# A change to a kernel

A Trainium2 kernel in raw Bass. Each change is traced through the code before it is run; then its result is given, and at the end why.

## The inputs

The reference program's inputs, by name, type and shape:

~~~text
x: float32 [4, 512, 256]
ctx_1024: float32 [4, 1024, 256]
mask_BxSxS2_bf1: bool [4, 512, 1024]
L0_xattn_w_sim: float32 [768]
L0_xattn_b_sim: float32 [1]
L0_xattn_W_qv: float32 [1024, 256]
L0_xattn_b_qv: float32 [256]
L0_ffn_gate_w: float32 [12, 256]
L0_ffn_expert_bias: float32 [12]
L0_ffn_w1: float32 [8, 512, 256]
L0_ffn_w2: float32 [8, 256, 512]
L1_xattn_Wq: float32 [256, 256]
L1_xattn_Wkv: float32 [256, 512]
L1_xattn_Wo: float32 [256, 256]
L1_ffn_Wg: float32 [256, 8]
L1_ffn_alpha: float32 [8]
L1_ffn_ln_w: float32 [8, 256]
L1_ffn_ln_b: float32 [8, 256]
L1_ffn_fc1_w: float32 [8, 256, 1024]
L1_ffn_fc1_b: float32 [8, 1024]
L1_ffn_fc2_w: float32 [8, 1024, 256]
L1_ffn_fc2_b: float32 [8, 256]
~~~

## The kernel

This version passes the check below. Parts that the changes do not touch are left out, as marked.

~~~python
from collections import namedtuple
from contextlib import ExitStack
import numpy as np
import concourse.bass as bass
from concourse import mybir
F32 = mybir.dt.float32
BF16 = mybir.dt.bfloat16
F32R = mybir.dt.float32r
I32 = mybir.dt.int32
U8 = mybir.dt.uint8
ALU = mybir.AluOpType
ACT = mybir.ActivationFunctionType
AX = mybir.AxisListType
ds = bass.ds
P = 128
B, S, D = 4, 512, 256
M = 1024
T = B * S // P
TB = S // P
KD = D // P
JC = M // P
H, HD = 4, 64
# ... lines 23 to 28 left out
LANES = 3
# ... lines 30 to 91 left out
def attention0(nc, m, dram):
    with ExitStack() as ctx:
        sem = lambda n: nc.alloc_semaphore(name="a_" + n)
        sb = lambda n, s, d=F32: ctx.enter_context(nc.sbuf_tensor("a_" + n, s, d))
        ps = lambda n, s: ctx.enter_context(nc.psum_tensor("a_" + n, s, F32))
        enc = [sb(f"enc{q}", [P, TB, D]) for q in range(3)]
        u_hi, u_lo = ([sb(f"u_{p}{q}", [P, KD, S], F32R) for q in range(2)] for p in ("hi", "lo"))
        ct_hi, ct_lo = ([sb(f"ct_{p}{q}", [P, KD, M], F32R) for q in range(2)] for p in ("hi", "lo"))
        cn_hi, cn_lo = ([sb(f"cn_{p}{q}", [P, JC, D], F32R) for q in range(2)] for p in ("hi", "lo"))
        raw = [sb(f"raw{q}", [P, KD * M]) for q in range(2)]
        prob = [sb(f"prob{q}", [P, M]) for q in range(2)]
        pt_hi, pt_lo = (sb(f"pt_{p}", [P, JC, S], F32R) for p in ("hi", "lo"))
# ... lines 104 to 126 left out
        sc = ps("sc", [P, M])
        tp = [ps(f"tp{q}", [P, S]) for q in range(2)]
        av = ps("av", [P, KD * S])
# ... lines 130 to 142 left out
        def bank(b, t):
# ... lines 144 to 148 left out
        with nc.Block() as block:
            @block.sync
            def _(sp):
# ... lines 152 to 184 left out
            def _(pe):
# ... lines 186 to 196 left out
                def scores(b, t):
# ... lines 198 to 205 left out
                    ts = slice(t * P, (t + 1) * P)
# ... lines 207 to 220 left out
                def values(b, pair, part):
                    q = b % 2
                    pe.wait_ge(s["pt_lo"], (b * TB + pair * 2 + 2) * 2)
                    if pair == 0 and part == 0:
                        pe.wait_ge(s["raw_lo"], b * 4 + 4)
                        if b:
                            pe.wait_ge(s["hq_a"], b)
                            pe.wait_ge(s["hq_d"], b)
                    ts = slice(pair * 2 * P, (pair + 1) * 2 * P)
                    js = range(part * (JC // 2), (part + 1) * (JC // 2))
                    for k in range(KD):
                        ks = slice(k * P, (k + 1) * P)
                        mm = three_passes([(cn_hi[q][:, j, ks], cn_lo[q][:, j, ks], pt_hi[:, j, ts], pt_lo[:, j, ts])
                                           for j in js], av[:, k * S + ts.start:k * S + ts.stop], part == 0, part == 1)
                    if pair and part:
                        mm.then_inc(s["av_done"], 1)
                def project(b):
                    def piece(t, first, last, rows):
                        ts = slice(t * P, (t + 1) * P)
                        for n, (lhs, rhs) in enumerate(rows):
                            mm = nc.tensor.matmul(ex[:, t * D:(t + 1) * D], lhs[:, n % KD, ts], rhs[n % KD],
                                                  start=(first and n == 0), stop=(last and n == len(rows) - 1))
                        return mm
                    of_hq = [(hq_t, [wqv[:, KD + k, :] for k in range(KD)])] * KD
                    of_enc = [(enc_t[b % 3], [wenc[:, k, :] for k in range(KD)])] * KD
                    of_prod = [(prod_t, [wqv[:, 2 * KD + k, :] for k in range(KD)])] * KD
                    pe.wait_ge(s["w_in"], 64)
                    pe.wait_ge(s["hc_ready"], b + 1)
                    pe.wait_ge(s["hq_a"], b + 1)
                    pe.wait_ge(s["hq_d"], b + 1)
                    piece(0, True, False, of_hq)
                    pe.wait_ge(s["wenc_ready"], b + 1)
                    piece(0, False, False, of_enc)
                    piece(2, True, False, of_hq + of_enc)
                    pe.wait_ge(s["prod_ready"], b + 1)
                    piece(0, False, True, of_prod)
                    piece(1, True, True, of_hq + of_enc + of_prod).then_inc(s["proj_done"], 1)
                    piece(2, False, True, of_prod)
                    piece(3, True, True, of_hq + of_enc + of_prod).then_inc(s["proj_done"], 1)
# ... lines 260 to 329 left out
            def _(act):
# ... lines 331 to 357 left out
                def high_parts(g):
                    tile = g % TB
                    for half, done in enumerate(("tp_lo", "tp_hi")):
                        act.wait_ge(s[done], g + 1)
                        nc.scalar.activation(pt_hi[:, half * 4:half * 4 + 4, tile * P:(tile + 1) * P],
                                             tp[half][:].rearrange("p (j i) -> p j i", i=P), ACT.Copy).then_inc(s["pt_hi"], 1)
# ... lines 364 to 412 left out
            def _(dve):
# ... lines 414 to 442 left out
                    nc.vector.tensor_reduce(nmax[:, g:g + 1], bank(b, t)[:], AX.X, ALU.max, negate=True).then_inc(s["max_done"], 1)
# ... lines 444 to 447 left out
                def low_parts(g):
                    tile = g % TB
                    for half in range(2):
                        js = slice(half * 4, half * 4 + 4)
                        dve.wait_ge(s["pt_hi"], g * 2 + half + 1)
                        nc.vector.tensor_tensor(pt_lo[:, js, tile * P:(tile + 1) * P], tp[half][:].rearrange("p (j i) -> p j i", i=P),
                                                pt_hi[:, js, tile * P:(tile + 1) * P], ALU.subtract).then_inc(s["pt_lo"], 1)
                def row_maximum(b):
                    dve.wait_ge(s["own_ready"], b * TB + TB)
                    dve.wait_ge(s["max_done"], b * TB + TB)
                    nc.vector.scalar_tensor_tensor(mtot[:], own[:, b * TB:(b + 1) * TB], bsim[:, 0:1],
                                                   nmax[:, b * TB:(b + 1) * TB], ALU.add, ALU.subtract).then_inc(s["mtot_ready"], 1)
                    dve.wait_ge(s["mtot_ready"], b + 1)
                    nc.vector.tensor_reduce(mrow[:], mtot[:], AX.X, ALU.max).then_inc(s["mrow_ready"], 1)
                def add_projection(p):
                    dve.wait_ge(s["bias_added"], p + 1)
                    for half in range(2):
                        dve.wait_ge(s["proj_done"], 2 * p + half + 1)
                        xs = m.x[:, p * TB + 2 * half:p * TB + 2 * half + 2, :]
                        nc.vector.tensor_tensor(xs, xs, ex[:, half * 512:(half + 1) * 512].rearrange("p (t d) -> p t d", d=D),
                                                ALU.add).then_inc(s["x_ready"], 1)
                    if p < B - 1:
                        dve.wait_ge(s["x_ready"], 2 * p + 2)
# ... lines 471 to 511 left out
                for b in range(1, B + 1):
# ... lines 513 to 547 left out
                    dve.wait_ge(s["av_done"], p + 1)
                    nc.vector.tensor_copy(hq_t[:, 1, :], av[:, S:2 * S]).then_inc(s["hq_d"], 1)
# ... lines 550 to 564 left out
            def _(pool):
# ... lines 566 to 568 left out
                def split_low_half(n, hi, lo, half):
                    pool.wait_ge(s["raw_hi"], n * 2 + half + 1)
                    nc.gpsimd.tensor_tensor(parts_of(lo, half), raw_of(n, half), parts_of(hi, half),
                                            ALU.subtract).then_inc(s["raw_lo"], 1)
                def normal(b, t):
                    g = b * TB + t
                    pool.wait_ge(s["inv_done"], g + 1)
                    apart(m, pool)
                    nc.gpsimd.tensor_scalar(prob[t % 2][:], prob[t % 2][:], rinv[:, g:g + 1], 1.0,
                                            ALU.mult, ALU.mult).then_inc(s["prob_ready"], 1)
# ... lines 579 to 610 left out
def attention1(nc, m, dram, e):
    with ExitStack() as ctx:
        sem = lambda n: nc.alloc_semaphore(name=n)
        sb = lambda n, s, d=F32: ctx.enter_context(nc.sbuf_tensor("c_" + n, s, d))
        ps = lambda n, s: ctx.enter_context(nc.psum_tensor("c_" + n, s, F32))
        xn = m.rows
        xn_hi, xn_lo = (sb(f"xn_{p}", [P, KD, S], F32R) for p in ("hi", "lo"))
        ctx_t = m.stage
        ctx_hi, ctx_lo = (a[:, 0:4, :].rearrange("p (k h) j -> p k (h j)", k=KD) for a in (m.split_hi, m.split_lo))
        wkv_hi, wkv_lo = (a[:, 4:6, :] for a in (m.split_hi, m.split_lo))
# ... lines 621 to 632 stand in the diff
        rinv = sb("rinv", [P, 4])
# ... lines 634 to 644 stand in the diff
        tp = [ps(f"tp{q}", [P, S]) for q in range(2)]
        xb = ps("xb", [P, S])
# ... lines 647 to 654 stand in the diff
        def three(a_hi, a_lo, b_hi, b_lo):
            return (a_hi, b_hi), (a_hi, b_lo), (a_lo, b_hi)
        def unit(b, u, side):
            return (b * UP + u) * 2 + side
        def ctx_piece(p):
            half, k = divmod(p, KD)
# ... lines 661 to 672 stand in the diff
        def mask_tile(pool, b, t):
# ... lines 674 to 683 left out
        def sync(sp):
# ... lines 685 to 688 left out
            def out_rows(b):
                sp.wait_ge(s["x_ready"], 2 * b + 2)
                sp.dma_start(dram["out"][b * S:(b + 1) * S, :].rearrange("(t p) d -> p t d", p=P),
# ... lines 692 to 702 stand in the diff
            for half in range(2):
                ts = slice(half * TB // 2, (half + 1) * TB // 2)
                for k in range(2):
                    sp.dma_start(y_of[0][k][:, ts, :], dram["ybuf"][k * ROWS + half * S // 2:k * ROWS + (half + 1) * S // 2, :]
                                 .rearrange("(t p) d -> p t d", p=P)).then_inc(s[f"y0_in{half}"], 16)
            sp.wait_ge(e["x_ready"], T)
# ... lines 709 to 734 left out
        def gpsimd(pool):
            pool.sem_inc(s["ctx_lo"], PIECES)
            def ctx_low(b, p):
                k, hs = ctx_piece(p)
                pool.wait_ge(s["ctx_hi"], b * PIECES + p + 1)
                nc.gpsimd.tensor_tensor(ctx_lo[:, k, hs], ctx_raw(b, p), ctx_hi[:, k, hs], ALU.subtract).then_inc(s["ctx_lo"], 1)
            def normal(b, u):
                for side in range(2):
                    n, w = unit(b, u, side), (2 * u + side) % 4
                    pool.wait_ge(s["inv_done"], n + 1)
                    apart(m, pool)
                    nc.gpsimd.tensor_scalar(prob[w][:], prob[w][:], rinv[:, w:w + 1], 1.0,
# ... lines 747 to 761 stand in the diff
                    pool.wait_ge(s[f"sum_d{b}"], 16)
                nc.gpsimd.dma_start(m.x[:, b * TB:(b + 1) * TB, :], scaled[k], accum_op=ALU.add).then_inc(s[f"sum_d{b}"], 16)
# ... lines 764 to 766 left out
            for b in range(B):
                for u in range(UP):
# ... lines 769 to 779 left out
        def tensor(pe):
            def three_passes(out, parts):
                pairs = [p for part in parts for p in three(*part)]
                for n, (lhs, rhs) in enumerate(pairs):
                    mm = nc.tensor.matmul(out, lhs, rhs, start=(n == 0), stop=(n == len(pairs) - 1))
                return mm
            def turn_x(k, bank):
                for t in range(TB):
                    mm = nc.tensor.transpose(bank[:, t * P:(t + 1) * P], xn[:, t, k * P:(k + 1) * P], ident)
                mm.then_inc(s["xn_tp"], 1)
            def k_proj(c, half, bank):
                cs = slice(c * P, (c + 1) * P)
                hs = slice(half * 512, (half + 1) * 512)
                three_passes(bank, [(wkv_hi[:, k, cs], wkv_lo[:, k, cs], ctx_hi[:, k, hs], ctx_lo[:, k, hs])
                                       for k in range(KD)]).then_inc(s["k_done"], 1)
            def q_proj(c, bank, ahead=False):
                cs = slice(c * P, (c + 1) * P)
                for k in range(KD):
                    if ahead:
                        pe.wait_ge(s["xn_lo"], k + 1)
                    pairs = three(wq_hi[:, k, cs], wq_lo[:, k, cs], xn_hi[:, k, :], xn_lo[:, k, :])
                    for n, (lhs, rhs) in enumerate(pairs):
                        mm = nc.tensor.matmul(bank, lhs, rhs, start=(k == 0 and n == 0), stop=(k == KD - 1 and n == 2))
                mm.then_inc(s["q_done"], 1)
            def v_proj(c, bank):
                for j in range(2):
                    js = slice((c * 2 + j) * P, (c * 2 + j + 1) * P)
                    mm = three_passes(bank[:, j * D:(j + 1) * D],
                                      [(ctx_hi[:, k, js], ctx_lo[:, k, js], wkv_hi[:, k, D:2 * D], wkv_lo[:, k, D:2 * D])
                                       for k in range(KD)])
                mm.then_inc(s["v_done"], 1)
            def scores(b, u):
                hp, t = divmod(u, TB)
                ts = slice(t * P, (t + 1) * P)
                if t == 0:
                    pe.wait_ge(s["k_lo"], (b * KD + hp) * 2 + 2)
                    pe.wait_ge(s["q_lo" if b or u else "q_hi"], b * KD + hp + 1)
                if b or u:
                    pe.wait_ge(s["max_done"], unit(b, u, 0))
                for half in range(2):
                    hs = slice(half * 512, (half + 1) * 512)
                    for n, (qx, kx) in enumerate(three(q_hi, q_lo, k_hi, k_lo)):
                        if b == 0 and u == 0 and n == 2:
                            pe.wait_ge(s["q_lo"], 1)
                        for side in range(2):
                            rows = slice(side * HD, (side + 1) * HD)
                            mm = nc.tensor.matmul(sc[side][:, hs], qx[rows, hp, ts], kx[rows, hp, hs],
                                                  start=(n == 0), stop=(n == 2))
                mm.then_inc(s["qk_done"], 1)
# ... lines 829 to 857 stand in the diff
            pe.wait_ge(e["y_ready"], 2 + NB)
            k_proj(0, 0, xb[:])
            k_proj(0, 1, av[:])
            k_proj(1, 0, sc[0][:, 0:512])
            k_proj(1, 1, sc[0][:, 512:1024])
            v_proj(0, sc[1][:, 0:512])
            v_proj(1, sc[1][:, 512:1024])
            pe.wait_ge(s["k_lo"], 2)
            v_proj(2, av[:])
            v_proj(3, xb[:])
            for _ in range(17):
                nc.tensor.matmul(tp[0][:], ctx_hi[:, 0, 0:P], ctx_hi[:, 0, 0:S], start=True, stop=True)
# ... lines 870 to 887 stand in the diff
                scores(b, 1)
# ... lines 889 to 931 stand in the diff
                    if before:
                        pe.wait_ge(s["x_ready"], b * 2)
# ... lines 934 to 940 stand in the diff
                turn(b, 4, 1)
                scores(b, 6)
                if more:
                    pe.wait_ge(s["xn_lo"], b * KD + 2 * KD)
# ... lines 945 to 951 stand in the diff
                    k_proj(0, 1, xb[:])
                turn(b, 5, 1)
                scores(b, 7)
                if more:
# ... lines 956 to 973 stand in the diff
                nc.scalar.activation(xn[:, t, :], m.x[:, ds(b * TB + t, 1), :].rearrange("p a d -> p (a d)"), ACT.Identity,
                                     scale=m.rstd[:, ds(b * TB + t, 1)], bias=m.nmr[:, ds(b * TB + t, 1)]).then_inc(s["xn_ready"], 1)
# ... lines 976 to 982 stand in the diff
                nc.scalar.activation(xn_hi[:, k, :], bank[:], ACT.Copy).then_inc(s["xn_hi"], 1)
            def k_high(b, c, half, bank):
                act.wait_ge(s["k_done"], (b * KD + c) * 2 + half + 1)
                nc.scalar.activation(k_hi[:, c, half * 512:(half + 1) * 512], bank, ACT.Copy).then_inc(s["k_hi"], 1)
# ... lines 987 to 1018 stand in the diff
                act.wait_ge(s["stat"], steps)
# ... lines 1020 to 1022 left out
            k_high(0, 0, 0, xb[:])
# ... lines 1024 to 1033 stand in the diff
            q_high(0, 0, xb)
            for b in range(B):
# ... lines 1036 to 1067 stand in the diff
                    ctx_high(b + 1, 0)
# ... lines 1069 to 1107 stand in the diff
                dve.wait_ge(s["xn_hi"], b * KD + k + 1)
                nc.vector.tensor_tensor(xn_lo[:, k, :], bank[:], xn_hi[:, k, :], ALU.subtract).then_inc(s["xn_lo"], 1)
            def add_experts(n):
# ... lines 1111 to 1115 left out
                nc.vector.scalar_tensor_tensor(m.x[:, t, :], y_of[0][k][:, t, :], m.g[:, k, t:t + 1], m.x[:, t, :],
# ... lines 1117 to 1123 left out
            def k_low(b, c, half, bank):
                hs = slice(half * 512, (half + 1) * 512)
                dve.wait_ge(s["k_hi"], (b * KD + c) * 2 + half + 1)
                nc.vector.tensor_tensor(k_lo[:, c, hs], bank, k_hi[:, c, hs], ALU.subtract).then_inc(s["k_lo"], 1)
            def q_low(b, c, bank):
# ... lines 1129 to 1139 stand in the diff
                    dve.wait_ge(s["qk_done"], b * UP + u + 1)
                    dve.wait_ge(s["minf_ready"], b * TB + t + 1)
                apart(m, dve)
                nc.vector.tensor_tensor_reduce(out=prob[w][:], in0=sc[side][:], in1=minf[:, t, :], scale=-1.0,
                                               scalar=BIG, op0=ALU.add, op1=ALU.min,
                                               accum_out=nmax[:, w:w + 1]).then_inc(s["max_done"], 1)
            def invert(b, u, side):
# ... lines 1147 to 1166 stand in the diff
                nc.vector.tensor_tensor(xs, xs, bank[:].rearrange("p (t d) -> p t d", d=D),
                                        ALU.add).then_inc(s["x_ready"], 1)
            def new_stats(b):
                dve.wait_ge(s["x_ready"], b * 2 + 2)
                batch_stats(nc, m, b).then_inc(s["x_bn"], 1)
# ... lines 1172 to 1182 stand in the diff
                inverse_std(nc, m, dve, s["stat"], s["sqrt_done"], cols(b, more), steps, roots)
                nc.vector.scalar_tensor_tensor(m.nmr[:, cols(b, more)], m.mean[:, cols(b, more)], -1.0, m.rstd[:, cols(b, more)],
                                               ALU.mult, ALU.mult).then_inc(s["stat"], 1)
            k_low(0, 0, 0, xb[:])
            k_low(0, 0, 1, av[:])
            k_low(0, 1, 0, sc[0][:, 0:512])
# ... lines 1189 to 1206 stand in the diff
            for b in range(B):
                before, more = b > 0, b < B - 1
# ... lines 1209 to 1252 stand in the diff
                    variance(nc, m, dve, s["stat"], cols(1, B - 1), 7)
                both_maxima(b, 4)
                if b == 0:
# ... lines 1256 to 1297 stand in the diff
        return Programs(sync, tensor, scalar, vector, gpsimd, s)
def experts(nc, m, dram, layer):
# ... lines 1300 to 1309 left out
    LAST = slice(T - TB, T)
# ... lines 1311 to 1317 left out
    with ExitStack() as ctx:
        sem = lambda n: nc.alloc_semaphore(name=tag + n)
        sb = lambda n, s, d=F32: ctx.enter_context(nc.sbuf_tensor(tag + n, s, d))
# ... lines 1321 to 1395 left out
        hid_hi, hid_lo = ([sb(f"hid_{p}{q}", [P, FC, P], F32R) for q in range(2)] for p in ("hi", "lo"))
# ... lines 1397 to 1402 left out
        ps = lambda n, s: ctx.enter_context(nc.psum_tensor(tag + n, s, F32))
# ... lines 1404 to 1433 left out
        def sync(sp):
# ... lines 1435 to 1450 left out
            sp.dma_start(dram["rows"][0:T * P, :].rearrange("(t p) d -> p t d", p=P), xn_all).then_inc(s["xn_out"], 16)
# ... lines 1452 to 1526 left out
        def scalar(act):
# ... lines 1528 to 1582 left out
            def step(n, j, turn):
# ... lines 1584 to 1602 left out
                if first:
                    part = split_part(n, j, turn)
# ... lines 1605 to 1610 left out
        def tensor(pe):
# ... lines 1612 to 1634 left out
            def low_parts(n):
                e = pe.value_load(m.ids[0:1, n:n + 1], min_val=0, max_val=E - 1)
                pe.wait_ge(s["w2_hi"], n + 1)
                for c in range(CH):
                    pe.wait_ge(s["w2_lo_act"], (n - PE_LOW[0]) * CH + c + 1)
                    nc.tensor.matmul(low[c % 2][:].rearrange("p a d -> p (a d)"), ident,
                                     w2[:, ds(e, 1), 2 * c:2 * c + 2, 1, :].bitcast(F32), start=True, stop=False)
                    nc.tensor.matmul(low[c % 2][:].rearrange("p a d -> p (a d)"), m.nident[:],
                                     w2[:, ds(e, 1), 2 * c:2 * c + 2, 0, :], start=False, stop=True).then_inc(s["w2_low_ps"], 1)
# ... lines 1644 to 1726 left out
        def vector(dve):
# ... lines 1728 to 1894 left out
            def step(n, j, turn):
# ... lines 1896 to 1901 left out
                if first:
                    part = split_part(n, j, turn)
# ... lines 1904 to 1913 left out
def build(nc, dram):
    m = Mem()
    with ExitStack() as top:
        m.sem = lambda name: top.enter_context(nc.semaphore(name))
        sb = lambda n, s, d=F32: top.enter_context(nc.sbuf_tensor(n, s, d))
# ... lines 1919 to 1935 left out
        with ExitStack() as kept:
# ... lines 1937 to 1941 left out
            with nc.cleanup_on_exit():
                first = experts(nc, m, dram, 0)
                second = attention1(nc, m, dram, first.sems)
                with nc.Block() as block:
                    @block.sync
                    def _(sp):
# ... lines 1948 to 1950 left out
                    def _(pe):
# ... lines 1952 to 1954 left out
                    def _(act):
# ... lines 1956 to 1958 left out
                    def _(dve):
# ... lines 1960 to 1962 left out
                    def _(pool):
# ... lines 1964 to 1973 left out
def kernel(x, ctx_1024, mask_BxSxS2_bf1, L0_xattn_w_sim, L0_xattn_b_sim, L0_xattn_W_qv, L0_xattn_b_qv,
# ... lines 1975 to 2008 left out
    dram = {n: nc.dram_tensor(f"in_{n}", a.shape, mybir.dt.from_np(a.dtype), kind="ExternalInput").ap()
            for n, a in host.items()}
    dram["rows"] = nc.dram_tensor("rows", [(T + LANES) * P, D], F32, kind="Internal").ap()
    dram["ybuf"] = nc.dram_tensor("ybuf", [2 * ROWS, D], F32, kind="Internal").ap()
    dram["gates"] = nc.dram_tensor("gates", [P * 2 * T, 1], F32, kind="Internal").ap()
    dram["out"] = nc.dram_tensor("out_x", [(T + 1) * P, D], F32, kind="ExternalOutput").ap()
# ... lines 2015 to 2017 left out
~~~

## The check

Each version is built for the chip and then run in the instruction-level simulator with its race detector on. The run must end, and the outputs must be finite and agree with the reference within bounds. A version can fail by a data race, a semaphore race, a deadlock, NaN or inf, wrong values, a read of memory that it has not written, or a refusal by the build. The simulator fills memory that was never written with NaN and refuses most reads of bytes that still belong to an earlier tile.

## Change 1, to the kernel above

~~~diff
--- before.py
+++ after.py
@@ -621,12 +621,12 @@
         wq_hi, wq_lo = (a[:, 6, :].rearrange("p (k d) -> p k d", k=KD) for a in (m.split_hi, m.split_lo))
         q_hi, q_lo = (sb(f"q_{p}", [P, KD, S], F32R) for p in ("hi", "lo"))
         k_hi, k_lo = (sb(f"k_{p}", [P, KD, M], F32R) for p in ("hi", "lo"))
-        v2 = sb("v2", [P, JC, H, 2 * HD], F32R)
+        v = sb("v", [P, JC, H, HD])
         prob = [sb(f"prob{q}", [P, M]) for q in range(4)]
-        pt_hi, pt_lo = ([sb(f"pt_{p}{q}", [P, JC, S], F32R) for q in range(2)] for p in ("hi", "lo"))
-        att_part = sb("att_part", [P, S])
+        pt = [sb(f"pt{q}", [P, JC, S]) for q in range(2)]
         att_t = sb("att_t", [P, KD, S])
-        att_odd = sb("att_odd", [P, 2 * P])
+        y_late = [[sb(f"y{b}_{k}", [P, TB, D]) for k in range(2)] for b in (2, 3)]
+        sb("gap", [P, 5504])
         wo = sb("wo", [P, KD, D])
         nmax = sb("nmax", [P, 4])
         rsum = sb("rsum", [P, 4])
@@ -634,11 +634,9 @@
         mask = sb("mask", [P, TB, M], U8)
         minf = sb("minf", [P, TB, M], BF16)
         tiles = lambda a: a.rearrange("p (t d) -> p t d", d=D)
-        halves = lambda a: a.rearrange("p (t h) j -> p t h j", h=KD)
-        by_half = lambda a: a.rearrange("p t (h j) -> p t h j", h=KD)
         att_rows = att_t[:].rearrange("p k s -> p (k s)")
         y_of = [(xn[:], tiles(ctx_t[:])), (tiles(prob[2][:]), tiles(prob[3][:])),
-                *[[halves(tile[:, :, (TB - 1) * P:TB * P].bitcast(F32)) for tile in pair] for pair in (pt_lo, pt_hi)]]
+                *[[tile[:] for tile in pair] for pair in y_late]]
         scaled = (tiles(att_rows), xn[:])
         cols = lambda b, more=1: slice(b * TB, (b + more) * TB)
         sc = [ps(f"sc{q}", [P, M]) for q in range(2)]
@@ -647,8 +645,8 @@
         av = ps("av", [P, S])
         ident = m.const[:, C_IDENT:C_IDENT + P]
         names = ("wo_in y0_in0 y0_in1 y1_in y2_in y3_in x_sum sum_p sum_d1 sum_d2 sum_d3 x_bn stat sqrt_done ctx_in0 ctx_in1 ctx_in2 ctx_in3 mask_in mfin_ready minf_ready ctx_hi ctx_lo xn_ready xn_tp "
-                 "xn_hi xn_lo q_done q_hi q_lo k_done k_hi k_lo v_done v_hi v_lo qk_done max_done exp_done inv_done prob_ready "
-                 "tp_lo tp_hi pt_hi pt_lo av_done att_half att_ready proj_done x_ready").split()
+                 "xn_hi xn_lo q_done q_hi q_lo k_done k_hi k_lo v_done v_in qk_done max_done exp_done inv_done prob_ready "
+                 "tp_lo tp_hi pt_act pt_dve av_done att_ready proj_done x_ready").split()
         s = {n: sem("c_" + n) for n in names}
         UP = 2 * TB
         PIECES = 2 * KD
@@ -661,12 +659,10 @@
             return k, slice(half * 512, (half + 1) * 512)
         def ctx_raw(b, p):
             return ctx_t[:, p % 2 * 512:(p % 2 + 1) * 512]
-        def heads_out(b, hp, pair):
-            if b % 2 and hp == 0 and pair == 0:
-                return att_odd[:]
+        def heads_out(hp, pair):
             return att_t[:, hp, pair * 2 * P:(pair + 1) * 2 * P]
-        def value_part(n):
-            return n // 4, n // 2 % 2, n % 2
+        def pair_cols(pair):
+            return slice(pair * 2 * P, (pair + 1) * 2 * P)
         def load_mask(sp, b):
             sp.dma_start(mask[:], dram["mask"][b * S:(b + 1) * S, :]
                          .rearrange("(t p) j -> p t j", p=P)).then_inc(s["mask_in"], 16)
@@ -692,11 +688,7 @@
                              m.x[:, b * TB:(b + 1) * TB, :]).then_inc(m.out_ready, 16)
             def load_y(b, k):
                 rows = dram["ybuf"][k * ROWS + b * S:k * ROWS + (b + 1) * S, :].rearrange("(t p) d -> p t d", p=P)
-                if b > 1:
-                    for h in range(KD):
-                        sp.dma_start(y_of[b][k][:, :, h, :], rows[:, :, h * P:(h + 1) * P]).then_inc(s[f"y{b}_in"], 16)
-                else:
-                    sp.dma_start(y_of[b][k], rows).then_inc(s[f"y{b}_in"], 16)
+                sp.dma_start(y_of[b][k], rows).then_inc(s[f"y{b}_in"], 16)
             sp.wait_ge(e["xn_out"], 32)
             for q in range(LANES):
                 sp.wait_ge(e["scattered"][q], 16 * (NB // LANES))
@@ -747,15 +739,14 @@
                                             ALU.mult, ALU.mult).then_inc(s["prob_ready"], 1)
             def add_experts(b, k):
                 part = (b - 1) * 2 + k
-                pool.wait_ge(s[f"y{b}_in"], 64 if b > 1 else 32)
+                pool.wait_ge(s[f"y{b}_in"], 32)
                 if b > 1:
                     pool.wait_ge(s[f"sum_d{b - 1}"], 16 * k + 16)
                 elif k:
                     pool.wait_ge(s["xn_tp"], KD)
                 apart(m, pool)
-                cols_of = by_half if b > 1 else lambda rows: rows
                 for t in range(TB):
-                    nc.gpsimd.tensor_scalar(cols_of(scaled[k])[:, t], y_of[b][k][:, t], m.g[:, k, b * TB + t:b * TB + t + 1],
+                    nc.gpsimd.tensor_scalar(scaled[k][:, t], y_of[b][k][:, t], m.g[:, k, b * TB + t:b * TB + t + 1],
                                             1.0, ALU.mult, ALU.mult).then_inc(s["sum_p"], 1)
                 pool.wait_ge(s["sum_p"], (part + 1) * TB)
                 if k:
@@ -829,29 +820,29 @@
             def turn(b, u, side):
                 n = unit(b, u, side)
                 pe.wait_ge(s["prob_ready"], n + 1)
-                for half, done in enumerate(("tp_lo", "tp_hi")):
+                for half, (done, kept) in enumerate((("tp_lo", "pt_act"), ("tp_hi", "pt_dve"))):
                     if n:
-                        pe.wait_ge(s["pt_lo"], n * 2 - 1 + half)
+                        pe.wait_ge(s[kept], n)
                     for j in range(JC // 2):
                         at = half * 512 + j * P
                         mm = nc.tensor.transpose(tp[half][:, j * P:(j + 1) * P], prob[(2 * u + side) % 4][:, at:at + P], ident)
                     mm.then_inc(s[done], 1)
-            def values(b, n):
-                hp, pair, side = value_part(n)
-                pe.wait_ge(s["pt_lo"], unit(b, hp * TB + pair * 2 + 1, side) * 2 + 2)
-                if b * 8 + n:
-                    pe.wait_ge(s["att_ready"], b * 8 + n)
-                ts = slice(pair * 2 * P, (pair + 1) * 2 * P)
-                for part in range(2):
-                    for j in range(JC):
-                        mm = nc.tensor.matmul(av[:, side * 2 * P:(side + 1) * 2 * P], v2[:, j, hp * 2 + side, :],
-                                              (pt_hi, pt_lo)[part][side][:, j, ts],
-                                              start=(part == 0 and j == 0), stop=(part == 1 and j == JC - 1))
+            def values(b, m):
+                hp, pair = divmod(m, 2)
+                n = unit(b, 2 * m + 1, 1) + 1
+                pe.wait_ge(s["pt_act"], n)
+                pe.wait_ge(s["pt_dve"], n)
+                if b * 4 + m >= 2:
+                    pe.wait_ge(s["att_ready"], b * 4 + m - 1)
+                for j in range(JC):
+                    for side in range(2):
+                        mm = nc.tensor.matmul(av[side * HD:(side + 1) * HD, pair_cols(pair)], v[:, j, hp * 2 + side, :],
+                                              pt[side][:, j, pair_cols(pair)], start=(j == 0), stop=(j == JC - 1))
                 mm.then_inc(s["av_done"], 1)
-            def project(b, half, bank):
-                for t in range(2 * half, 2 * half + 2):
+            def project(half, bank):
+                for t in range(2):
                     for k in range(KD):
-                        mm = nc.tensor.matmul(bank[:, (t % 2) * D:(t % 2 + 1) * D], heads_out(b, k, half)[:, (t % 2) * P:(t % 2 + 1) * P],
+                        mm = nc.tensor.matmul(bank[:, t * D:(t + 1) * D], heads_out(k, half)[:, t * P:(t + 1) * P],
                                               wo[:, k, :], start=(k == 0), stop=(k == KD - 1))
                 mm.then_inc(s["proj_done"], 1)
             pe.wait_ge(e["split_lo"], PARTS)
@@ -870,18 +861,17 @@
             pe.wait_ge(s["xn_ready"], TB)
             for k in range(KD):
                 turn_x(k, tp[k])
-            pe.wait_ge(s["v_lo"], 4)
+            pe.wait_ge(s["v_in"], 4)
             q_proj(0, xb[:], ahead=True)
             for b in range(B):
                 before, more = b > 0, b < B - 1
                 if not before:
                     pe.wait_ge(s["k_lo"], 4)
-                    pe.wait_ge(s["v_lo"], 2)
+                    pe.wait_ge(s["v_in"], 2)
                 scores(b, 0)
                 if before:
                     k_proj(1, 0, xb[:])
                     turn(b - 1, 7, 0)
-                    values(b - 1, 5)
                     pe.wait_ge(s["k_lo"], b * 4 + 3)
                     k_proj(1, 1, xb[:])
                     turn(b - 1, 7, 1)
@@ -889,43 +879,40 @@
                 pe.wait_ge(s["k_lo"], b * 4 + 4)
                 q_proj(1, xb[:])
                 if not before:
-                    pe.wait_ge(s["v_lo"], 4)
+                    pe.wait_ge(s["v_in"], 4)
                 turn(b, 0, 0)
                 if before:
-                    values(b - 1, 6)
+                    values(b - 1, 3)
                 turn(b, 0, 1)
-                if before:
-                    values(b - 1, 7)
                 scores(b, 2)
                 if before:
                     pe.wait_ge(s["q_lo"], b * KD + 2)
                     v_proj(0, xb[:])
                 turn(b, 1, 0)
                 if before:
-                    pe.wait_ge(s["v_lo"], b * 4 + 1)
+                    pe.wait_ge(s["v_in"], b * 4 + 1)
                     v_proj(1, xb[:])
                 turn(b, 1, 1)
                 if before:
-                    pe.wait_ge(s["v_lo"], b * 4 + 2)
+                    pe.wait_ge(s["v_in"], b * 4 + 2)
                     v_proj(2, xb[:])
                 scores(b, 3)
                 if before:
-                    pe.wait_ge(s["v_lo"], b * 4 + 3)
+                    pe.wait_ge(s["v_in"], b * 4 + 3)
                     v_proj(3, xb[:])
                 turn(b, 2, 0)
-                pe.wait_ge(s["v_lo"], b * 4 + 4)
+                pe.wait_ge(s["v_in"], b * 4 + 4)
                 values(b, 0)
                 turn(b, 2, 1)
                 scores(b, 4)
                 if before:
                     pe.wait_ge(s["wo_in"], 16)
-                    pe.wait_ge(s["att_ready"], b * 8)
-                    project(b - 1, 0, xb)
+                    pe.wait_ge(s["att_ready"], b * 4)
+                    project(0, xb)
                 turn(b, 3, 0)
-                values(b, 1)
                 if before:
                     pe.wait_ge(s["x_ready"], b * 2 - 1)
-                    project(b - 1, 1, xb)
+                    project(1, xb)
                 turn(b, 3, 1)
                 scores(b, 5)
                 if more:
@@ -934,7 +921,7 @@
                     pe.wait_ge(s["xn_ready"], b * TB + 2 * TB)
                     turn_x(0, xb)
                 turn(b, 4, 0)
-                values(b, 2)
+                values(b, 1)
                 if more:
                     pe.wait_ge(s["xn_lo"], b * KD + KD + 1)
                     turn_x(1, xb)
@@ -945,7 +932,6 @@
                     pe.wait_ge(s["ctx_lo"], b * PIECES + PIECES + 2)
                     k_proj(0, 0, xb[:])
                 turn(b, 5, 0)
-                values(b, 3)
                 if more:
                     pe.wait_ge(s["k_lo"], b * 4 + 5)
                     pe.wait_ge(s["ctx_lo"], b * PIECES + 2 * PIECES)
@@ -956,18 +942,17 @@
                     pe.wait_ge(s["k_lo"], b * 4 + 6)
                     q_proj(0, xb[:])
                 turn(b, 6, 0)
-                values(b, 4)
+                values(b, 2)
                 turn(b, 6, 1)
             turn(B - 1, 7, 0)
-            values(B - 1, 5)
             turn(B - 1, 7, 1)
-            values(B - 1, 6)
-            values(B - 1, 7)
-            pe.wait_ge(s["att_ready"], B * 8)
+            pe.wait_ge(s["att_ready"], B * 4 - 1)
             pe.wait_ge(s["x_ready"], B * 2 - 2)
-            project(B - 1, 0, xb)
-            pe.wait_ge(s["pt_lo"], B * UP * 4)
-            project(B - 1, 1, tp[1])
+            project(0, xb)
+            values(B - 1, 3)
+            pe.wait_ge(s["att_ready"], B * 4)
+            pe.wait_ge(s["pt_dve"], B * UP * 2)
+            project(1, tp[1])
         def scalar(act):
             def x_norm(b, t):
                 act.wait_ge(s["stat"], 15)
@@ -976,7 +961,7 @@
             def ctx_high(b, p):
                 k, hs = ctx_piece(p)
                 act.wait_ge(s[f"ctx_in{p}"], b * 16)
-                act.wait_ge(s["v_hi"], b * 4)
+                act.wait_ge(s["v_in"], b * 4)
                 nc.scalar.activation(ctx_hi[:, k, hs], ctx_raw(b, p), ACT.Copy).then_inc(s["ctx_hi"], 1)
             def x_high(b, k, bank):
                 act.wait_ge(s["xn_tp"], b * KD + k + 1)
@@ -987,32 +972,29 @@
             def q_high(b, c, bank):
                 act.wait_ge(s["q_done"], b * KD + c + 1)
                 nc.scalar.activation(q_hi[:, c, :], bank[:], ACT.Copy, scale=SCALE).then_inc(s["q_hi"], 1)
-            def v_high(b, c, bank):
+            def keep_v(b, c, bank):
                 act.wait_ge(s["v_done"], b * 4 + c + 1)
-                nc.scalar.activation(v2[:, 2 * c:2 * c + 2, :, 0:HD],
-                                     bank.rearrange("p (j h d) -> p j h d", h=H, d=HD), ACT.Copy).then_inc(s["v_hi"], 1)
+                nc.scalar.activation(v[:, 2 * c:2 * c + 2, :, :],
+                                     bank.rearrange("p (j h d) -> p j h d", h=H, d=HD), ACT.Copy).then_inc(s["v_in"], 1)
             def exponentials(b, u, side):
                 w = (2 * u + side) % 4
                 act.wait_ge(s["max_done"], unit(b, u, side) + 1)
                 nc.scalar.activation(prob[w][:], prob[w][:], ACT.Exp, scale=-1.0, bias=nmax[:, w:w + 1],
                                      accum_out=rsum[:, w:w + 1]).then_inc(s["exp_done"], 1)
-            def high_parts(b, u, side):
+            def keep_first(b, u, side):
                 t = u % TB
-                for half, done in enumerate(("tp_lo", "tp_hi")):
-                    act.wait_ge(s[done], unit(b, u, side) + 1)
-                    nc.scalar.activation(pt_hi[side][:, half * 4:half * 4 + 4, t * P:(t + 1) * P],
-                                         tp[half][:].rearrange("p (j i) -> p j i", i=P), ACT.Copy).then_inc(s["pt_hi"], 1)
-            def head_part(b, n):
-                hp, pair, side = value_part(n)
-                mine, other = (slice(0, HD), slice(HD, P)) if side == 0 else (slice(HD, P), slice(0, HD))
-                act.wait_ge(s["av_done"], b * 8 + n + 1)
-                nc.scalar.activation(att_part[mine, pair * 2 * P:(pair + 1) * 2 * P],
-                                     av[other, side * 2 * P:(side + 1) * 2 * P], ACT.Copy).then_inc(s["att_half"], 1)
-            def high_and_exp(b, u):
+                act.wait_ge(s["tp_lo"], unit(b, u, side) + 1)
+                nc.scalar.activation(pt[side][:, 0:4, t * P:(t + 1) * P], tp[0][:].rearrange("p (j i) -> p j i", i=P),
+                                     ACT.Copy).then_inc(s["pt_act"], 1)
+            def keep_heads(b, m):
+                hp, pair = divmod(m, 2)
+                act.wait_ge(s["av_done"], b * 4 + m + 1)
+                nc.scalar.activation(heads_out(hp, pair), av[:, pair_cols(pair)], ACT.Copy).then_inc(s["att_ready"], 1)
+            def keep_and_exp(b, u):
                 if u:
-                    high_parts(b, u - 1, 0)
+                    keep_first(b, u - 1, 0)
                 elif b:
-                    high_parts(b - 1, 7, 0)
+                    keep_first(b - 1, 7, 0)
                 exponentials(b, u, 0)
                 exponentials(b, u, 1)
             def root(b, more, steps):
@@ -1024,10 +1006,10 @@
             k_high(0, 0, 1, av[:])
             k_high(0, 1, 0, sc[0][:, 0:512])
             k_high(0, 1, 1, sc[0][:, 512:1024])
-            v_high(0, 0, sc[1][:, 0:512])
-            v_high(0, 1, sc[1][:, 512:1024])
-            v_high(0, 2, av[:])
-            v_high(0, 3, xb[:])
+            keep_v(0, 0, sc[1][:, 0:512])
+            keep_v(0, 1, sc[1][:, 512:1024])
+            keep_v(0, 2, av[:])
+            keep_v(0, 3, xb[:])
             root(0, 1, 6)
             for k in range(KD):
                 x_high(0, k, tp[k])
@@ -1036,32 +1018,29 @@
                 before, more = b > 0, b < B - 1
                 if before:
                     k_high(b, 1, 0, xb[:])
-                high_and_exp(b, 0)
+                keep_and_exp(b, 0)
                 if before:
-                    head_part(b - 1, 5)
                     k_high(b, 1, 1, xb[:])
-                    high_parts(b - 1, 7, 1)
+                    keep_first(b - 1, 7, 1)
                 q_high(b, 1, xb)
-                high_and_exp(b, 1)
+                keep_and_exp(b, 1)
                 if before:
-                    head_part(b - 1, 6)
-                high_parts(b, 0, 1)
+                    keep_heads(b - 1, 3)
+                keep_first(b, 0, 1)
                 if before:
-                    head_part(b - 1, 7)
-                if before:
-                    v_high(b, 0, xb[:])
-                high_parts(b, 1, 0)
+                    keep_v(b, 0, xb[:])
+                keep_first(b, 1, 0)
                 exponentials(b, 2, 0)
                 if before:
-                    v_high(b, 1, xb[:])
+                    keep_v(b, 1, xb[:])
                 exponentials(b, 2, 1)
-                high_parts(b, 1, 1)
+                keep_first(b, 1, 1)
                 if before:
-                    v_high(b, 2, xb[:])
-                    v_high(b, 3, xb[:])
-                high_and_exp(b, 3)
-                head_part(b, 0)
-                high_parts(b, 2, 1)
+                    keep_v(b, 2, xb[:])
+                    keep_v(b, 3, xb[:])
+                keep_and_exp(b, 3)
+                keep_heads(b, 0)
+                keep_first(b, 2, 1)
                 if b == 0:
                     root(1, B - 1, 13)
                 if more:
@@ -1069,39 +1048,35 @@
                     ctx_high(b + 1, 1)
                     if b:
                         x_norm(b + 1, 0)
-                high_and_exp(b, 4)
-                head_part(b, 1)
-                high_parts(b, 3, 1)
+                keep_and_exp(b, 4)
+                keep_first(b, 3, 1)
                 if more:
                     for t in range(1 if b else 0, TB):
                         x_norm(b + 1, t)
                 if more:
                     x_high(b + 1, 0, xb)
-                high_and_exp(b, 5)
-                head_part(b, 2)
+                keep_and_exp(b, 5)
+                keep_heads(b, 1)
                 if more:
                     x_high(b + 1, 1, xb)
-                high_parts(b, 4, 1)
+                keep_first(b, 4, 1)
                 if more:
                     ctx_high(b + 1, 2)
                     ctx_high(b + 1, 3)
                 if more:
                     k_high(b + 1, 0, 0, xb[:])
-                high_and_exp(b, 6)
-                head_part(b, 3)
+                keep_and_exp(b, 6)
                 if more:
                     k_high(b + 1, 0, 1, xb[:])
-                high_parts(b, 5, 1)
+                keep_first(b, 5, 1)
                 if more:
                     q_high(b + 1, 0, xb)
-                high_and_exp(b, 7)
-                head_part(b, 4)
-                high_parts(b, 6, 1)
-            high_parts(B - 1, 7, 0)
-            head_part(B - 1, 5)
-            high_parts(B - 1, 7, 1)
-            for n in (6, 7):
-                head_part(B - 1, n)
+                keep_and_exp(b, 7)
+                keep_heads(b, 2)
+                keep_first(b, 6, 1)
+            keep_first(B - 1, 7, 0)
+            keep_first(B - 1, 7, 1)
+            keep_heads(B - 1, 3)
             root(0, B - 1, 21)
         def vector(dve):
             def x_low(b, k, bank):
@@ -1129,11 +1104,6 @@
                 dve.wait_ge(s["q_hi"], b * KD + c + 1)
                 nc.vector.scalar_tensor_tensor(q_lo[:, c, :], bank[:], SCALE, q_hi[:, c, :],
                                                ALU.mult, ALU.subtract).then_inc(s["q_lo"], 1)
-            def v_low(b, c, bank):
-                dve.wait_ge(s["v_hi"], b * 4 + c + 1)
-                js = slice(2 * c, 2 * c + 2)
-                nc.vector.tensor_tensor(v2[:, js, :, HD:2 * HD], bank.rearrange("p (j h d) -> p j h d", h=H, d=HD),
-                                        v2[:, js, :, 0:HD], ALU.subtract).then_inc(s["v_lo"], 1)
             def maximum(b, u, side):
                 t, w = u % TB, (2 * u + side) % 4
                 if side == 0:
@@ -1147,20 +1117,11 @@
                 w = (2 * u + side) % 4
                 dve.wait_ge(s["exp_done"], unit(b, u, side) + 1)
                 nc.vector.reciprocal(rinv[:, w:w + 1], rsum[:, w:w + 1]).then_inc(s["inv_done"], 1)
-            def low_parts(b, u, side):
+            def keep_second(b, u, side):
                 t = u % TB
-                for half in range(2):
-                    js = slice(half * 4, half * 4 + 4)
-                    dve.wait_ge(s["pt_hi"], unit(b, u, side) * 2 + half + 1)
-                    nc.vector.tensor_tensor(pt_lo[side][:, js, t * P:(t + 1) * P], tp[half][:].rearrange("p (j i) -> p j i", i=P),
-                                            pt_hi[side][:, js, t * P:(t + 1) * P], ALU.subtract).then_inc(s["pt_lo"], 1)
-            def head_sum(b, n):
-                hp, pair, side = value_part(n)
-                mine = slice(0, HD) if side == 0 else slice(HD, P)
-                ts = slice(pair * 2 * P, (pair + 1) * 2 * P)
-                dve.wait_ge(s["att_half"], b * 8 + n + 1)
-                nc.vector.tensor_tensor(heads_out(b, hp, pair)[mine, :], av[mine, side * 2 * P:(side + 1) * 2 * P], att_part[mine, ts],
-                                        ALU.add).then_inc(s["att_ready"], 1)
+                dve.wait_ge(s["tp_hi"], unit(b, u, side) + 1)
+                nc.vector.tensor_copy(pt[side][:, 4:8, t * P:(t + 1) * P], tp[1][:].rearrange("p (j i) -> p j i", i=P)
+                                      ).then_inc(s["pt_dve"], 1)
             def add_projection(b, half, bank):
                 dve.wait_ge(s["proj_done"], b * 2 + half + 1)
                 xs = m.x[:, ds(b * TB + 2 * half, 2), :]
@@ -1172,11 +1133,11 @@
             def both_maxima(b, u):
                 maximum(b, u, 0)
                 maximum(b, u, 1)
-            def low_and_inverse(b, u):
+            def keep_and_inverse(b, u):
                 if u:
-                    low_parts(b, u - 1, 0)
+                    keep_second(b, u - 1, 0)
                 elif b:
-                    low_parts(b - 1, 7, 0)
+                    keep_second(b - 1, 7, 0)
                 invert(b, u, 0)
                 invert(b, u, 1)
             def late_scale(b, more, steps, roots):
@@ -1189,18 +1150,14 @@
             k_low(0, 1, 1, sc[0][:, 512:1024])
             for n in range(TB):
                 add_experts(n)
-            v_low(0, 0, sc[1][:, 0:512])
             for n in range(TB, 2 * TB):
                 add_experts(n)
             summed(0)
             dve.wait_ge(s["x_bn"], 1)
             variance(nc, m, dve, s["stat"], cols(0))
-            v_low(0, 1, sc[1][:, 512:1024])
             inverse_std(nc, m, dve, s["stat"], s["sqrt_done"], cols(0))
             for t in range(TB):
                 normalise(nc, m, xn[:, t, :], t).then_inc(s["xn_ready"], 1)
-            v_low(0, 2, av[:])
-            v_low(0, 3, xb[:])
             for k in range(KD):
                 x_low(0, k, tp[k])
             q_low(0, 0, xb)
@@ -1209,44 +1166,30 @@
                 both_maxima(b, 0)
                 if before:
                     k_low(b, 1, 0, xb[:])
-                low_and_inverse(b, 0)
+                keep_and_inverse(b, 0)
                 if before:
                     k_low(b, 1, 1, xb[:])
-                    head_sum(b - 1, 5)
-                    low_parts(b - 1, 7, 1)
+                    keep_second(b - 1, 7, 1)
                 if b == 0:
                     dve.wait_ge(s["sum_p"], 2 * TB)
                 both_maxima(b, 1)
                 if b == 0:
                     summed(1)
                 q_low(b, 1, xb)
-                low_and_inverse(b, 1)
-                if before:
-                    head_sum(b - 1, 6)
-                low_parts(b, 0, 1)
-                if before:
-                    head_sum(b - 1, 7)
+                keep_and_inverse(b, 1)
+                keep_second(b, 0, 1)
                 both_maxima(b, 2)
-                if before:
-                    v_low(b, 0, xb[:])
-                low_parts(b, 1, 0)
+                keep_second(b, 1, 0)
                 invert(b, 2, 0)
-                if before:
-                    v_low(b, 1, xb[:])
                 invert(b, 2, 1)
-                low_parts(b, 1, 1)
-                if before:
-                    v_low(b, 2, xb[:])
-                else:
+                keep_second(b, 1, 1)
+                if not before:
                     summed(2)
                 both_maxima(b, 3)
-                if before:
-                    v_low(b, 3, xb[:])
-                low_and_inverse(b, 3)
+                keep_and_inverse(b, 3)
                 if b == 0:
                     dve.wait_ge(s["sum_d3"], 16)
-                head_sum(b, 0)
-                low_parts(b, 2, 1)
+                keep_second(b, 2, 1)
                 if b == 0:
                     summed(3)
                     dve.wait_ge(s["x_bn"], B)
@@ -1256,42 +1199,35 @@
                     late_scale(1, B - 1, 7, 2)
                 if before:
                     add_projection(b - 1, 0, xb)
-                low_and_inverse(b, 4)
+                keep_and_inverse(b, 4)
                 if before:
                     add_projection(b - 1, 1, xb)
-                head_sum(b, 1)
-                low_parts(b, 3, 1)
+                keep_second(b, 3, 1)
                 both_maxima(b, 5)
                 if more:
                     x_low(b + 1, 0, xb)
-                low_and_inverse(b, 5)
+                keep_and_inverse(b, 5)
                 if more:
                     x_low(b + 1, 1, xb)
-                head_sum(b, 2)
-                low_parts(b, 4, 1)
+                keep_second(b, 4, 1)
                 both_maxima(b, 6)
                 if more:
                     k_low(b + 1, 0, 0, xb[:])
-                low_and_inverse(b, 6)
+                keep_and_inverse(b, 6)
                 if more:
                     k_low(b + 1, 0, 1, xb[:])
-                head_sum(b, 3)
-                low_parts(b, 5, 1)
+                keep_second(b, 5, 1)
                 both_maxima(b, 7)
                 if more:
                     q_low(b + 1, 0, xb)
-                low_and_inverse(b, 7)
-                head_sum(b, 4)
-                low_parts(b, 6, 1)
+                keep_and_inverse(b, 7)
+                keep_second(b, 6, 1)
                 if before:
                     new_stats(b - 1)
-            low_parts(B - 1, 7, 0)
-            head_sum(B - 1, 5)
-            low_parts(B - 1, 7, 1)
+            keep_second(B - 1, 7, 0)
+            keep_second(B - 1, 7, 1)
             dve.wait_ge(s["x_bn"], 2 * B - 1)
             variance(nc, m, dve, s["stat"], cols(0, B - 1), 15)
-            for n in (6, 7):
-                head_sum(B - 1, n)
             late_scale(0, B - 1, 15, 3)
             add_projection(B - 1, 0, xb)
             add_projection(B - 1, 1, tp[1])
~~~

### Trace

**Step 1. The hunks in order.**
- Buffers: `v2` becomes `v` (F32). Four F32R `pt_hi`/`pt_lo` buffers become two F32 `pt`. `att_part` and `att_odd` go, while `y_late` and `gap` arrive.
- `y_of[2]` and `y_of[3]` become plain tiles. `halves` and `by_half` go.
- Semaphores: `v_hi`/`v_lo` become `v_in`, `pt_hi`/`pt_lo` become `pt_act`/`pt_dve`, and `att_half` goes.
- `heads_out` loses its `b % 2` branch, so heads always go to `att_t`.
- `load_y` and Pool `add_experts`: one DMA per `k`, so the wait is 32.
- PE: `turn` waits per bank. `values` runs four times per `b`, both sides in one call. `project` loses `b`.
- ACT: `keep_v`, `keep_first`, `keep_heads`. The last writes `att_t`.
- DVE: `v_low`, `low_parts` and `head_sum` go, and `keep_second` comes. The `sum_d3` wait stays on DVE.

**Step 2. Space.** Removed per partition: `v2` 16384, `pt` pairs 65536, `att_part` 2048, `att_odd` 1024, in all 84992 bytes. Added: `v` 8192, `pt` 32768, `y_late` 16384, `gap` 22016, in all 79360 bytes. The total shrinks by 5632 bytes.

**Step 3. Y loads.** Does the wait of 32 match? Two values of `k`, each one DMA of 16, give 32. The lines placing `load_y` after earlier users of those bytes are partly left out, so the aliasing of `y_late` stays undecided.

**Step 4. Transpose banks.** `turn` for unit n waits `pt_act` ≥ n before `tp[0]` and `pt_dve` ≥ n before `tp[1]`. ACT reads only `tp[0]` and DVE only `tp[1]`, each incrementing once per unit. For unit 0 the earlier readers of `tp` are `x_high` and `x_low`; `q_proj(0, ahead=True)` waits `xn_lo` 1 and then 2, and each `x_low` waits `xn_hi`. The banks are free.

**Step 5. The probability buffers.** `maximum(b,2,0)` rewrites `prob[0]`. DVE has run `keep_second(b,0,0)` and `keep_second(b,0,1)`, which wait `tp_hi`, incremented after the second half of the transposes. For b > 0, `keep_second(b-1,7,1)` stands before `both_maxima(b,1)`. The removed `low_parts` waits are replaced.

**Step 6. `pt` reuse.** Unit (b,4,0) overwrites column tile 0, read by `values(b,0)`. PE issues that before `turn(b,4,0)`, and both writers wait on that turn's `tp_lo` or `tp_hi`. Unit (b,6,0) overwrites tile 2, read by `values(b,1)` after `turn(b,4,0)`. For the next batch, `values(b,3)` runs after `turn(b+1,0,0)` and reads tiles 2 and 3, while unit (b+1,0) writes tile 0 only. Tile 2 is rewritten after `turn(b+1,2,0)`. MATMULs complete in program order, by the Trainium skill's TensorE page, so this closes.

**Step 7. The `av` bank.** `values` waits `att_ready` ≥ b*4+m-1, which covers only m-2. Can `values(b,1)` write the bank while `keep_heads(b,0)` reads it? `values(b,1)` follows `turn(b,4,0)`, which waits `pt_act` ≥ unit(b,4,0), meaning `keep_first(b,3,1)`. On ACT's FIFO that stands behind `keep_heads(b,0)`. Likewise `keep_heads(b,1)` precedes `keep_first(b,4,1)`, and `keep_heads(b,2)` precedes `keep_first(b,6,1)`. `keep_heads(b-1,3)` precedes `keep_first(b,0,1)`, which `turn(b,1,0)` needs. No two engines meet in the bank. Side 0 writes partitions 0–63 and side 1 writes 64–127. Interleaved `start` matmuls clear bits in different quadrants, so the two groups do not damage each other.

**Step 8. Deadlock.** `values(b,0)` waits both counters at unit(b,1,1)+1 = b*16+4. `turn(b,2,0)` already needed the same 4 at b = 0. ACT reaches `keep_heads(b,0)` after `exponentials(b,3,1)`, which needs `scores(b,3)`, issued earlier on PE. At the tail, `att_ready` ≥ 15 needs `keep_heads(3,2)`, then `values(3,3)` lets ACT reach 16. `pt_dve` ends at 4*8*2 = 64, the awaited value. No cycle shows.

**Step 9. V counters.** `v_in` reaches 4 per batch. At batch b, `v_proj(c)` waits b*4+c before rewriting `xb`, and `ctx_high(b)` waits b*4. `scores(0,0)` waits `v_in` 2 before `sc[1]` is rewritten. These close.

**Step 10. `att_t` across batches.** Does the dropped `att_odd` matter? Take b = 1. PE order: `turn(1,2,0)`, `values(1,0)`, `turn(1,2,1)`, `scores(1,4)`, wait `att_ready` ≥ 4, `project(0, xb)`. That project belongs to batch 0 and reads `heads_out(k, 0)` = `att_t[:, k, 0:256]` for k = 0 and 1.
ACT order: `keep_and_exp(1,3)`, `keep_heads(1,0)`, `keep_first(1,2,1)`. `keep_heads(1,0)` waits only `av_done` ≥ 5, given by `values(1,0)`, ahead of the project, and writes `att_t[:, 0, 0:256]`. Those are bytes the project still reads.

**Step 11. Is there a hidden order?** For the write to follow the read, ACT would need something after `project(0)`. Its nearest waits are `tp_lo` of unit (1,2,0), `max_done` of (1,3,1), and `av_done` 5; all come from PE work ahead of the project. For the read to follow the write, PE would need `pt_act` from `keep_first(1,2,1)`; its last such need before the project is in `turn(1,2,1)`, met by `keep_first(1,2,0)`, before `keep_heads(1,0)`. `scores(1,4)` waits `max_done` of (1,3), which does not include it. `att_ready` ≥ 4 is met by `keep_heads(0,3)`. The two accesses are unordered. Before the change, odd b put this one block in `att_odd`, and even b found the preceding odd batch's block there. The same race recurs at b = 2 and 3.

**Step 12. Staging in `att_t`.** `scaled[0]` is also `att_rows`. The wait `dve.wait_ge(s["sum_d3"], 16)` guarded `head_sum(0,0)` on DVE. Now ACT's `keep_heads(0,0)` writes `att_t` with only `av_done` ≥ 1, and the DVE wait stands ahead of `keep_second(0,2,1)`, which ACT does not need there. The guard therefore does not cover the new writer. Whether Pool's issue order hides this lies in left-out lines, so it is a second, possible race of the same kind.

**Step 13. Weighing.** Space, counts, banks and `pt` reuse hold. The missing order between `keep_heads(1,0)` and batch 0's `project(0)` holds on every schedule, since no wait joins them. The staging overlap may be met even earlier, in batch 0, and is of the same class. Wrong values could follow, but the race detector should report first. The forecast is a data race on `att_t`.

Verdict before the run: it fails with a data race (chance of passing: 4 in 100).

### Result

The version failed with a data race.

~~~text
RaceCondition: Single-core race (core 0)
WRITE(c_att_t) without proper synchronization with prior op READ(c_att_t) that updates c_sum_d3 to 16, but this WRITE only waited on c_sum_d3 >= 0. The prior op is SDMA packets on SWDGE queue 0 (qPoolDynamic) engines 0,1,2,3,4,5,6,7,8,9,10,11,12,13,14,15 (#82 on engine 0).
Prior Instruction I-8082 :  PL DMACopy wait:S[c_sum_p]>=20 out=[dt.float32@x_set+3072:[[4096, 128], [1, 1024]]] in=[dt.float32@c_att_t_set:[[1024, 128], [1, 1024]]] queue=qPoolDynamic mode=Copy oob_is_err=True cce_op=AluOpType.add single_packet=False ant_dge_precooked=False  update:S[c_sum_d3]+=16
Current Instruction I-6101 : ACT Activation wait:S[c_av_done]>=1 out=[dt.float32@c_att_t_set:[[1024, 128], [1, 256]]] in=[dt.float32@c_av_set:[[512, 128], [1, 256]], 0, 1, 0] func=ActivationFunctionType.Copy  update:S[c_att_ready]++1
~~~

## Trying a fix

Step 12 found the reported fault: SWDGE I-8082 reads `att_t` and raises `sum_d3` to 16; ACT I-6101, `keep_heads(0,0)`, waits only `av_done` ≥ 1. ACT must wait itself. Steps 10 and 11 give the sibling: `keep_heads(b,0)` must also follow `project(0)`, at `proj_done` 2b-1.

~~~diff
--- before.py
+++ after.py
@@ -989,4 +989,9 @@
             def keep_heads(b, m):
                 hp, pair = divmod(m, 2)
+                if m == 0:
+                    if b:
+                        act.wait_ge(s["proj_done"], b * 2 - 1)
+                    else:
+                        act.wait_ge(s["sum_d3"], 16)
                 act.wait_ge(s["av_done"], b * 4 + m + 1)
                 nc.scalar.activation(heads_out(hp, pair), av[:, pair_cols(pair)], ACT.Copy).then_inc(s["att_ready"], 1)
~~~

The `sum_d3` wait puts ACT behind the staging DMA, the `proj_done` wait behind batch b-1's reads of the same block. `project(0)` needs `scores(b,4)` and `att_ready` 4b, neither behind the held `keep_heads(b,0)`, so no cycle shows. DVE already waited for `sum_d3` at the matching place. Later blocks follow `project(1)` through `av_done`. Aliasing of `y_late` and left-out Pool order remain the risk, a modest one. Chance of passing: 85 in 100.

The patched version passed the check.

The pass confirms both waits together: the DMA's read and, for b > 0, the reads by `project(0)` now come before the head copy into the block. The patched version was not run on a chip. It cures the fault and keeps the single `att_t`; it gives up the overlap of that copy with `project(0)`. The remark on `y_late` and Pool order guessed at left-out lines. The sentence that ACT must wait itself is too strict: any chain of waits that orders the DMA's read before the copy would do.

## Why change 1 failed

The deciding rule is the Trainium skill's DMA page: a compute engine's work may count on a DMA having finished with its bytes once it is ordered after the full count of the completion semaphore; here nothing ordered ACT's head copy after the DMA's read. Before the change the wait stood on the writer's own queue, directly before `head_sum(b, 0)`. The `project` overlap has a like rule: a copy may reuse a block only when it is ordered after the block's last read; `att_odd` had kept the blocks apart. A chip is exposed too, since head values can replace expert terms before the DMA reads them. How often that would happen was not run.

The trace in hindsight. The forecast of a data race on `att_t` was right. Step 12 named the reported pair but called it only possible, resting on left-out Pool lines; the result settles that doubt. The lead finding, steps 10 and 11, was another race. The printed code supports it, but the message does not name it and it was not run alone. Step 3 left the aliasing of `y_late` undecided; the patched version keeps those buffers and passes. Step 9 is wrong for `c` = 0: in the loop `v_proj(0)` waits `q_lo`, for the last readers of `xb`, and not `v_in`; the bank is still free. Steps 10 to 12 decide the case and hold.

To carry over. When a change moves a buffer's write to another engine, list the waits that stood before the old write, including a one-time wait on a DMA that reads an alias of the buffer, and check that each still orders the new write, by a wait on the new writer's queue or by a chain of waits that reaches it. Check also whether a double buffer removed with it kept the previous batch's data from being overwritten.
